# A hand-synchronised two-layer CIN tower with gathered embeddings, rotated field products, split-precision matmuls and a three-layer top network

A Trainium2 kernel in raw Bass, reviewed for correctness before it was run.

## The reference

~~~python
import numpy as np
import jax
import jax.numpy as jnp
def _softmax(x, axis=-1):
    return jax.nn.softmax(x, axis=axis)
def _gelu(x):
    return jax.nn.gelu(x, approximate=True)
def _silu(x):
    return jax.nn.silu(x)
def _sigmoid(x):
    return jax.nn.sigmoid(x)
def _layernorm(x, axis=-1, eps=1e-05):
    m = jnp.mean(x, axis=axis, keepdims=True)
    v = jnp.var(x, axis=axis, keepdims=True)
    return (x - m) / jnp.sqrt(v + eps)
def _scatter_add(tgt, idx, src, axis=0):
    return tgt.at[idx].add(src)
def _segment_sum(src, seg, n):
    return jax.ops.segment_sum(src, seg, n)
kernel_name = 'mk_dlrm_tower_d1_rec_r8_3b42af'
def setup_inputs(seed: int=0):
    np.random.seed(seed)
    _w = jnp.asarray
    def _rec_inputs():
        import jax
        import jax.numpy as jnp
        _tk = jax.random.key(seed)
        dense_ctx = jax.random.normal(jax.random.fold_in(_tk, 190), (512, 16), jnp.float32)
        ids = jnp.stack([jax.random.randint(jax.random.fold_in(_tk, 200 + f), (512,), 0, v, jnp.int32) for f, v in enumerate([1000, 1250, 1000, 1250, 12500, 12500, 1000, 125000, 1250, 125000, 125000, 12500, 1000, 12500, 1250, 12500, 12500, 1250, 1250, 1250, 1000, 1000, 12500, 1250, 1250, 1000, 1250, 1250, 1250, 1250, 1000, 1000])], axis=1)
        tbl_0 = 0.05 * jax.random.normal(jax.random.fold_in(_tk, 500 + 0), (1000, 64), jnp.float32)
        tbl_1 = 0.05 * jax.random.normal(jax.random.fold_in(_tk, 500 + 1), (1250, 64), jnp.float32)
        tbl_2 = 0.05 * jax.random.normal(jax.random.fold_in(_tk, 500 + 2), (1000, 64), jnp.float32)
        tbl_3 = 0.05 * jax.random.normal(jax.random.fold_in(_tk, 500 + 3), (1250, 64), jnp.float32)
        tbl_4 = 0.05 * jax.random.normal(jax.random.fold_in(_tk, 500 + 4), (12500, 64), jnp.float32)
        tbl_5 = 0.05 * jax.random.normal(jax.random.fold_in(_tk, 500 + 5), (12500, 64), jnp.float32)
        tbl_6 = 0.05 * jax.random.normal(jax.random.fold_in(_tk, 500 + 6), (1000, 64), jnp.float32)
        tbl_7 = 0.05 * jax.random.normal(jax.random.fold_in(_tk, 500 + 7), (125000, 64), jnp.float32)
        tbl_8 = 0.05 * jax.random.normal(jax.random.fold_in(_tk, 500 + 8), (1250, 64), jnp.float32)
        tbl_9 = 0.05 * jax.random.normal(jax.random.fold_in(_tk, 500 + 9), (125000, 64), jnp.float32)
        tbl_10 = 0.05 * jax.random.normal(jax.random.fold_in(_tk, 500 + 10), (125000, 64), jnp.float32)
        tbl_11 = 0.05 * jax.random.normal(jax.random.fold_in(_tk, 500 + 11), (12500, 64), jnp.float32)
        tbl_12 = 0.05 * jax.random.normal(jax.random.fold_in(_tk, 500 + 12), (1000, 64), jnp.float32)
        tbl_13 = 0.05 * jax.random.normal(jax.random.fold_in(_tk, 500 + 13), (12500, 64), jnp.float32)
        tbl_14 = 0.05 * jax.random.normal(jax.random.fold_in(_tk, 500 + 14), (1250, 64), jnp.float32)
        tbl_15 = 0.05 * jax.random.normal(jax.random.fold_in(_tk, 500 + 15), (12500, 64), jnp.float32)
        tbl_16 = 0.05 * jax.random.normal(jax.random.fold_in(_tk, 500 + 16), (12500, 64), jnp.float32)
        tbl_17 = 0.05 * jax.random.normal(jax.random.fold_in(_tk, 500 + 17), (1250, 64), jnp.float32)
        tbl_18 = 0.05 * jax.random.normal(jax.random.fold_in(_tk, 500 + 18), (1250, 64), jnp.float32)
        tbl_19 = 0.05 * jax.random.normal(jax.random.fold_in(_tk, 500 + 19), (1250, 64), jnp.float32)
        tbl_20 = 0.05 * jax.random.normal(jax.random.fold_in(_tk, 500 + 20), (1000, 64), jnp.float32)
        tbl_21 = 0.05 * jax.random.normal(jax.random.fold_in(_tk, 500 + 21), (1000, 64), jnp.float32)
        tbl_22 = 0.05 * jax.random.normal(jax.random.fold_in(_tk, 500 + 22), (12500, 64), jnp.float32)
        tbl_23 = 0.05 * jax.random.normal(jax.random.fold_in(_tk, 500 + 23), (1250, 64), jnp.float32)
        tbl_24 = 0.05 * jax.random.normal(jax.random.fold_in(_tk, 500 + 24), (1250, 64), jnp.float32)
        tbl_25 = 0.05 * jax.random.normal(jax.random.fold_in(_tk, 500 + 25), (1000, 64), jnp.float32)
        tbl_26 = 0.05 * jax.random.normal(jax.random.fold_in(_tk, 500 + 26), (1250, 64), jnp.float32)
        tbl_27 = 0.05 * jax.random.normal(jax.random.fold_in(_tk, 500 + 27), (1250, 64), jnp.float32)
        tbl_28 = 0.05 * jax.random.normal(jax.random.fold_in(_tk, 500 + 28), (1250, 64), jnp.float32)
        tbl_29 = 0.05 * jax.random.normal(jax.random.fold_in(_tk, 500 + 29), (1250, 64), jnp.float32)
        tbl_30 = 0.05 * jax.random.normal(jax.random.fold_in(_tk, 500 + 30), (1000, 64), jnp.float32)
        tbl_31 = 0.05 * jax.random.normal(jax.random.fold_in(_tk, 500 + 31), (1000, 64), jnp.float32)
        _rk = jax.random.fold_in(_tk, 7)
        W_top1 = 0.0693375 * jax.random.normal(jax.random.fold_in(_tk, 801), (208, 512), jnp.float32)
        W_top2 = 0.0441942 * jax.random.normal(jax.random.fold_in(_tk, 802), (512, 256), jnp.float32)
        W_top3 = 0.0625 * jax.random.normal(jax.random.fold_in(_tk, 803), (256, 1), jnp.float32)
        b_top1 = jnp.zeros((512,), jnp.float32)
        b_top2 = jnp.zeros((256,), jnp.float32)
        return (dense_ctx, ids, tbl_0, tbl_1, tbl_2, tbl_3, tbl_4, tbl_5, tbl_6, tbl_7, tbl_8, tbl_9, tbl_10, tbl_11, tbl_12, tbl_13, tbl_14, tbl_15, tbl_16, tbl_17, tbl_18, tbl_19, tbl_20, tbl_21, tbl_22, tbl_23, tbl_24, tbl_25, tbl_26, tbl_27, tbl_28, tbl_29, tbl_30, tbl_31, W_top1, b_top1, W_top2, b_top2, W_top3)
    dense_ctx, ids, tbl_0, tbl_1, tbl_2, tbl_3, tbl_4, tbl_5, tbl_6, tbl_7, tbl_8, tbl_9, tbl_10, tbl_11, tbl_12, tbl_13, tbl_14, tbl_15, tbl_16, tbl_17, tbl_18, tbl_19, tbl_20, tbl_21, tbl_22, tbl_23, tbl_24, tbl_25, tbl_26, tbl_27, tbl_28, tbl_29, tbl_30, tbl_31, W_top1, b_top1, W_top2, b_top2, W_top3 = _rec_inputs()
    def _L0_rec_setup():
        import jax, jax.numpy as jnp
        import numpy as np
        F0 = 32
        D = 64
        B = 256
        def _cin_layer(h, h0, W, b):
            Hn = h.shape[1]
            Mn = h0.shape[1]
            Wr = W.reshape(W.shape[0], Hn, Mn)
            x = jnp.einsum('bhd,bmd,ohm->bod', h, h0, Wr) + b[None, :, None]
            return jax.nn.relu(x)
        key = jax.random.key(seed)
        k1, k2, k3 = jax.random.split(key, 3)
        inputs = jax.random.normal(k1, (B, F0, D), dtype=jnp.float32)
        W1 = jax.random.normal(k2, (128, F0 * F0), dtype=jnp.float32) * (1.0 / np.sqrt(F0 * F0))
        b1 = jnp.zeros((128,), dtype=jnp.float32)
        W2 = jax.random.normal(k3, (128, 64 * F0), dtype=jnp.float32) * (1.0 / np.sqrt(64 * F0))
        b2 = jnp.zeros((128,), dtype=jnp.float32)
        return {'inputs': inputs, 'W1': W1, 'b1': b1, 'W2': W2, 'b2': b2}
    _L0_rec_all = _L0_rec_setup()
    _L0_rec_in = {k: v for k, v in _L0_rec_all.items() if k in ('W1', 'b1', 'W2', 'b2')}
    del _L0_rec_all
    return {'dense_ctx': dense_ctx, 'ids': ids, 'tbl_0': tbl_0, 'tbl_1': tbl_1, 'tbl_2': tbl_2, 'tbl_3': tbl_3, 'tbl_4': tbl_4, 'tbl_5': tbl_5, 'tbl_6': tbl_6, 'tbl_7': tbl_7, 'tbl_8': tbl_8, 'tbl_9': tbl_9, 'tbl_10': tbl_10, 'tbl_11': tbl_11, 'tbl_12': tbl_12, 'tbl_13': tbl_13, 'tbl_14': tbl_14, 'tbl_15': tbl_15, 'tbl_16': tbl_16, 'tbl_17': tbl_17, 'tbl_18': tbl_18, 'tbl_19': tbl_19, 'tbl_20': tbl_20, 'tbl_21': tbl_21, 'tbl_22': tbl_22, 'tbl_23': tbl_23, 'tbl_24': tbl_24, 'tbl_25': tbl_25, 'tbl_26': tbl_26, 'tbl_27': tbl_27, 'tbl_28': tbl_28, 'tbl_29': tbl_29, 'tbl_30': tbl_30, 'tbl_31': tbl_31, 'W_top1': W_top1, 'b_top1': b_top1, 'W_top2': W_top2, 'b_top2': b_top2, 'W_top3': W_top3, 'L0_rec_W1': _L0_rec_in['W1'], 'L0_rec_b1': _L0_rec_in['b1'], 'L0_rec_W2': _L0_rec_in['W2'], 'L0_rec_b2': _L0_rec_in['b2']}
def reference(dense_ctx, ids, tbl_0, tbl_1, tbl_2, tbl_3, tbl_4, tbl_5, tbl_6, tbl_7, tbl_8, tbl_9, tbl_10, tbl_11, tbl_12, tbl_13, tbl_14, tbl_15, tbl_16, tbl_17, tbl_18, tbl_19, tbl_20, tbl_21, tbl_22, tbl_23, tbl_24, tbl_25, tbl_26, tbl_27, tbl_28, tbl_29, tbl_30, tbl_31, W_top1, b_top1, W_top2, b_top2, W_top3, L0_rec_W1, L0_rec_b1, L0_rec_W2, L0_rec_b2):
    import jax
    import jax.numpy as jnp
    def _L0_rec_ref(inputs, W1, b1, W2, b2):
        import jax, jax.numpy as jnp
        import numpy as np
        F0 = 32
        D = 64
        B = 256
        def _cin_layer(h, h0, W, b):
            Hn = h.shape[1]
            Mn = h0.shape[1]
            Wr = W.reshape(W.shape[0], Hn, Mn)
            x = jnp.einsum('bhd,bmd,ohm->bod', h, h0, Wr) + b[None, :, None]
            return jax.nn.relu(x)
        h0 = inputs
        x1 = _cin_layer(h0, h0, W1, b1)
        next_hidden = x1[:, :64]
        direct1 = x1[:, 64:]
        direct2 = _cin_layer(next_hidden, h0, W2, b2)
        result = jnp.concatenate([direct1, direct2], axis=1)
        return jnp.sum(result, axis=-1)
    e = jnp.stack([tbl_0[ids[:, 0]], tbl_1[ids[:, 1]], tbl_2[ids[:, 2]], tbl_3[ids[:, 3]], tbl_4[ids[:, 4]], tbl_5[ids[:, 5]], tbl_6[ids[:, 6]], tbl_7[ids[:, 7]], tbl_8[ids[:, 8]], tbl_9[ids[:, 9]], tbl_10[ids[:, 10]], tbl_11[ids[:, 11]], tbl_12[ids[:, 12]], tbl_13[ids[:, 13]], tbl_14[ids[:, 14]], tbl_15[ids[:, 15]], tbl_16[ids[:, 16]], tbl_17[ids[:, 17]], tbl_18[ids[:, 18]], tbl_19[ids[:, 19]], tbl_20[ids[:, 20]], tbl_21[ids[:, 21]], tbl_22[ids[:, 22]], tbl_23[ids[:, 23]], tbl_24[ids[:, 24]], tbl_25[ids[:, 25]], tbl_26[ids[:, 26]], tbl_27[ids[:, 27]], tbl_28[ids[:, 28]], tbl_29[ids[:, 29]], tbl_30[ids[:, 30]], tbl_31[ids[:, 31]]], axis=1)
    z = _L0_rec_ref(e, L0_rec_W1, L0_rec_b1, L0_rec_W2, L0_rec_b2)
    z = z.reshape(z.shape[0], -1)
    h = jnp.concatenate([z, dense_ctx], axis=1)
    h = jnp.maximum(h @ W_top1 + b_top1, 0.0)
    h = jnp.maximum(h @ W_top2 + b_top2, 0.0)
    y = h @ W_top3
    return y
_drawn_inputs = setup_inputs
def setup_inputs(seed=0):
    import zlib
    import numpy as np
    out = dict(_drawn_inputs(seed))
    spreads = {'b_top1': (0.0, 2.0),
     'b_top2': (0.0, 2.0),
     'L0_rec_b1': (0.0, 0.322),
     'L0_rec_b2': (0.0, 0.686)}
    factors = {'tbl_0': 8.0,
     'tbl_1': 8.0,
     'tbl_2': 8.0,
     'tbl_3': 8.0,
     'tbl_4': 8.0,
     'tbl_5': 8.0,
     'tbl_6': 8.0,
     'tbl_7': 8.0,
     'tbl_8': 8.0,
     'tbl_9': 8.0,
     'tbl_10': 8.0,
     'tbl_11': 8.0,
     'tbl_12': 8.0,
     'tbl_13': 8.0,
     'tbl_14': 8.0,
     'tbl_15': 8.0,
     'tbl_16': 8.0,
     'tbl_17': 8.0,
     'tbl_18': 8.0,
     'tbl_19': 8.0,
     'tbl_20': 8.0,
     'tbl_21': 8.0,
     'tbl_22': 8.0,
     'tbl_23': 8.0,
     'tbl_24': 8.0,
     'tbl_25': 8.0,
     'tbl_26': 8.0,
     'tbl_27': 8.0,
     'tbl_28': 8.0,
     'tbl_29': 8.0,
     'tbl_30': 8.0,
     'tbl_31': 8.0,
     'L0_rec_W1': 8.0,
     'L0_rec_W2': 8.0,
     'dense_ctx': 8.0}
    for name, (base, spread) in spreads.items():
        noise = np.random.default_rng([zlib.crc32(name.encode()), seed]).standard_normal(out[name].shape)
        drawn = base * np.exp(spread * noise) if base else spread * noise
        out[name] = jnp.asarray(drawn.astype(out[name].dtype))
    for name, factor in factors.items():
        out[name] = (out[name] * factor).astype(out[name].dtype)
    return out
~~~

## The kernel

A first version; none has passed the check yet.

The kernel gathers 32 embeddings per sample, writes each 16-sample tile twice in a row to DRAM, and reads it back at rotated row offsets, so that elementwise products of partitions cover every field pair. Layer 1 folds symmetric pairs into 16 rotations, plus rotation 16 handled in float32r high and low parts. Layer 2 runs 16 chunks, four of them as three float32r matmuls in place of fp32. All five engines are pipelined over 32 tiles with counting semaphores, and a small dense network ends the run.

~~~python
import concourse.bass as bass
from concourse import mybir
from contextlib import ExitStack
BATCH, FIELDS, DIM = 512, 32, 64
HIDDEN, DIRECT1, OUT2 = 64, 64, 128
DENSE, TOP1, TOP2 = 16, 512, 256
P = 128
QUAD = 32
BANK = 512
SAMPLES = 16
COLS = SAMPLES * DIM
TILES = BATCH // SAMPLES
PER_GATHER = P // FIELDS
GATHERS = SAMPLES // PER_GATHER
ROTS = FIELDS * HIDDEN // P // 2
CHUNKS1 = 4
CHUNKS2 = 2 * ROTS
SCRATCH_ROWS = 2 * FIELDS
SPLIT2 = (2, 5, 8, 11)
LAG = 2
PLAIN_PER_TILE = CHUNKS1 + CHUNKS2 - len(SPLIT2)
PLAIN_SLOTS = 8
PRODUCT_SLOTS = 2
PART_SLOTS = 4
assert (2 * PLAIN_PER_TILE) % PLAIN_SLOTS == 0
assert (2 * len(SPLIT2)) % PART_SLOTS == 0 and (2 * len(SPLIT2)) % PRODUCT_SLOTS == 0
assert CHUNKS2 - 1 not in SPLIT2
def cin_tower(nc, tables, ids, bases, w1a, w1b, w1c, b1, w2, b2, dense_t, wa, wb, bt1, wt2, bt2, wt3, y):
    F32, F32R, I32 = mybir.dt.float32, mybir.dt.float32r, mybir.dt.int32
    ALU, ACT, AX = mybir.AluOpType, mybir.ActivationFunctionType, mybir.AxisListType
    ctx = ExitStack()
    with ctx:
        def sb(name, shape, dt=F32):
            return ctx.enter_context(nc.sbuf_tensor(name, shape, dt))
        def ps(name, shape):
            return ctx.enter_context(nc.psum_tensor(name, shape, F32))
        def sem(name):
            return ctx.enter_context(nc.semaphore(name))
        scratch = nc.dram_tensor("embedded", [TILES, SCRATCH_ROWS, COLS], F32, kind="Internal").ap()
        ids_sb = sb("ids_sb", [P, TILES * GATHERS], I32)
        bases_sb = sb("bases_sb", [P, TILES * GATHERS], I32)
        rows_sb = sb("rows_sb", [P, TILES * GATHERS], I32)
        rows_now = sb("rows_now", [P, 2, GATHERS], I32)
        fetched = sb("fetched", [P, 2, GATHERS * DIM])
        unrot = sb("unrot", [P, COLS])
        rot16 = sb("rot16", [P, COLS])
        rot = sb("rot", [P, 2, ROTS, COLS])
        plain = sb("plain", [P, PLAIN_SLOTS, COLS])
        product = sb("product", [P, PRODUCT_SLOTS, COLS])
        part_hi = sb("part_hi", [P, PART_SLOTS, COLS], F32R)
        part_lo = sb("part_lo", [P, PART_SLOTS, COLS], F32R)
        mid_product = sb("mid_product", [P, COLS])
        middle = sb("middle", [P, COLS], F32R)
        hid = sb("hid", [P, 2, 2, COLS])
        dir1 = sb("dir1", [P, COLS])
        dir2 = sb("dir2", [P, COLS])
        w1_sb = sb("w1_sb", [P, CHUNKS1, P])
        w1c_sb = sb("w1c_sb", [P, P])
        w1c_parts = sb("w1c_parts", [P, P], F32R)
        w2_sb = sb("w2_sb", [P, CHUNKS2, P])
        w2_hi = sb("w2_hi", [P, len(SPLIT2), P], F32R)
        w2_lo = sb("w2_lo", [P, len(SPLIT2), P], F32R)
        b1_sb = sb("b1_sb", [P, 1])
        b2_sb = sb("b2_sb", [P, 1])
        za = sb("za", [P, BATCH])
        zb = sb("zb", [P, BATCH])
        wa_sb = sb("wa_sb", [P, TOP1])
        wb_sb = sb("wb_sb", [P, TOP1])
        bt1_sb = sb("bt1_sb", [P, TOP1 // P])
        wt2_sb = sb("wt2_sb", [P, TOP1 // P, TOP2])
        bt2_sb = sb("bt2_sb", [P, TOP2 // P])
        wt3_sb = sb("wt3_sb", [P, TOP2 // P])
        w1b_sb = plain[:, PLAIN_SLOTS - 1, 0:CHUNKS1 * P].rearrange("p (j o) -> p j o", o=P)
        top1 = plain[:, 0:2, :].rearrange("p a c -> p (a c)").rearrange("p (u b) -> p u b", u=TOP1 // P)
        top2 = plain[:, 2, :].rearrange("p (u b) -> p u b", u=TOP2 // P)
        y_sb = plain[0:1, 3, 0:BATCH]
        acc1 = ps("acc1", [P, 2, COLS])
        acc2 = ps("acc2", [P, 2, COLS])
        ids_loaded = sem("ids_loaded")
        rows_ready = sem("rows_ready")
        rows_taken = sem("rows_taken")
        waits_passed = sem("waits_passed")
        fetch_done = [sem(f"fetch_done{i}") for i in range(2)]
        spread_done = [sem(f"spread_done{i}") for i in range(2)]
        rot_a_loaded = [sem(f"rot_a_loaded{i}") for i in range(2)]
        rot_b_loaded = [sem(f"rot_b_loaded{i}") for i in range(2)]
        w1_loaded = sem("w1_loaded")
        w2_loaded = sem("w2_loaded")
        top_loaded = sem("top_loaded")
        w1_ready = sem("w1_ready")
        w1c_rounded = sem("w1c_rounded")
        w2_rounded = sem("w2_rounded")
        w2_ready = sem("w2_ready")
        plain_ready = sem("plain_ready")
        plain_free = sem("plain_free")
        mid_product_ready = sem("mid_product_ready")
        mid_hi_ready = sem("mid_hi_ready")
        middle_ready = sem("middle_ready")
        product_ready = sem("product_ready")
        hi_ready = sem("hi_ready")
        lo_ready = sem("lo_ready")
        parts_free = sem("parts_free")
        acc1_done = sem("acc1_done")
        hid_ready = sem("hid_ready")
        dir1_ready = sem("dir1_ready")
        dir1_free = sem("dir1_free")
        dir2_ready = sem("dir2_ready")
        dir2_free = sem("dir2_free")
        sums_ready = sem("sums_ready")
        top1_done = sem("top1_done")
        top1_ready = sem("top1_ready")
        top2_done = sem("top2_done")
        top2_ready = sem("top2_ready")
        top3_done = sem("top3_done")
        y_ready = sem("y_ready")
        y_stored = sem("y_stored")
        N1, N2 = CHUNKS1, CHUNKS2 - len(SPLIT2)
        S2 = len(SPLIT2)
        def plain_before1(t):
            return 0 if isinstance(t, int) and t == 0 else t * (N1 + N2) - N2
        def plain_before2(t, last=False):
            return t * (N1 + N2) + (1 if last else 2) * N1
        def layer2_plain_upto(c):
            return sum(x not in SPLIT2 for x in range(c + 1))
        def slot_plain1(par, first):
            return 0 if first else (par * (N1 + N2) - N2) % PLAIN_SLOTS
        def slot_plain2(par, last):
            return (par * (N1 + N2) + (1 if last else 2) * N1) % PLAIN_SLOTS
        def chunk_made(eng, t, c, last=False):
            if c in SPLIT2:
                eng.wait_ge(product_ready, S2 * t + SPLIT2.index(c) + 1)
            else:
                eng.wait_ge(plain_ready, plain_before2(t, last) + layer2_plain_upto(c))
        block = ctx.enter_context(nc.Block())
        @block.gpsimd
        def _(pool):
            pool.wait_ge(ids_loaded, 32)
            nc.gpsimd.tensor_tensor(rows_sb[:], ids_sb[:], bases_sb[:], ALU.add).then_inc(rows_ready, 1)
            pool.wait_ge(rows_ready, 1)
            def fetch(t, par, turn):
                if not (isinstance(turn, int) and turn == 0):
                    pool.wait_ge(spread_done[par], 32 * turn)
                    pool.sem_inc(waits_passed, 1)
                nc.gpsimd.tensor_copy(rows_now[:, par, :], rows_sb[:, bass.ds(t * GATHERS, GATHERS)]).then_inc(rows_taken, 1)
                pool.wait_ge(rows_taken, t + 1)
                pool.sem_inc(waits_passed, 1)
                for g in range(GATHERS):
                    nc.gpsimd.indirect_dma_start(
                        out=fetched[:, par, g * DIM:(g + 1) * DIM], out_offset=None, in_=tables,
                        in_offset=bass.IndirectOffsetOnAxis(ap=rows_now[:, par, g:g + 1], axis=0),
                    ).then_inc(fetch_done[par], 16)
            fetch(0, 0, 0)
            fetch(1, 1, 0)
            with pool.Fori(1, TILES // 2) as i:
                for par in range(2):
                    fetch(2 * i + par, par, i)
        @block.sync
        def _(sp):
            sp.dma_start(ids_sb[:], ids).then_inc(ids_loaded, 16)
            sp.dma_start(bases_sb[:], bases).then_inc(ids_loaded, 16)
            def spread(t, par, turn):
                sp.wait_ge(fetch_done[par], 16 * GATHERS * (turn + 1))
                for half in range(2):
                    dst = scratch[bass.ds(t, 1), half * FIELDS:(half + 1) * FIELDS, :]
                    sp.dma_start(dst.rearrange("o m (s c) -> (o m) s c", s=PER_GATHER),
                                 fetched[:, par, :]).then_inc(spread_done[par], 16)
            def rotated(t, first_row, quad_step):
                rows = scratch[bass.ds(t, 1), first_row:first_row + FIELDS, :].rearrange("o m c -> (o m) c")
                return bass.AP(tensor=rows.tensor, offset=rows.offset,
                               ap=[[quad_step * COLS, P // QUAD], [COLS, QUAD], [1, COLS]])
            def load(t, par, turn):
                again = not (isinstance(turn, int) and turn == 0)
                sp.wait_ge(spread_done[par], 32 * (turn + 1))
                if not (isinstance(t, int) and t == 0):
                    sp.wait_ge(plain_ready, plain_before1(t - 1) + N1)
                sp.dma_start(rot16[:], rotated(t, 16, 0)).then_inc(rot_a_loaded[par], 16)
                sp.dma_start(unrot[:], rotated(t, 0, 0)).then_inc(rot_a_loaded[par], 16)
                for j in range(ROTS):
                    if again:
                        chunk_made(sp, t - 2, 2 * j + 1)
                    sp.dma_start(rot[:, par, j, :], rotated(t, 4 * j, 1)).then_inc(
                        (rot_a_loaded if j < CHUNKS1 else rot_b_loaded)[par], 16)
            spread(0, 0, 0)
            load(0, 0, 0)
            spread(1, 1, 0)
            load(1, 1, 0)
            spread(2, 0, 1)
            load(2, 0, 1)
            with sp.Fori(1, TILES // 2 - 1) as i:
                spread(2 * i + 1, 1, i)
                load(2 * i + 1, 1, i)
                spread(2 * i + 2, 0, i + 1)
                load(2 * i + 2, 0, i + 1)
            spread(TILES - 1, 1, TILES // 2 - 1)
            load(TILES - 1, 1, TILES // 2 - 1)
            sp.wait_ge(y_ready, 1)
            sp.dma_start(y, y_sb).then_inc(y_stored, 16)
            sp.wait_ge(y_stored, 16)
        @block.vector
        def _(dve):
            dve.wait_ge(w1_loaded, 64)
            nc.vector.tensor_tensor(w1_sb[:], w1_sb[:], w1b_sb, ALU.add).then_inc(w1_ready, 1)
            dve.wait_ge(w1c_rounded, 1)
            for q in (1, 3):
                at = slice(q * QUAD, (q + 1) * QUAD)
                nc.vector.tensor_tensor(w1c_parts[at, :], w1c_sb[at, :], w1c_parts[at, :].bitcast(F32),
                                        ALU.subtract).then_inc(w1_ready, 1)
            def split_weights():
                for k, c in enumerate(SPLIT2):
                    dve.wait_ge(w2_rounded, k + 1)
                    nc.vector.tensor_tensor(w2_lo[:, k, :], w2_sb[:, c, :], w2_hi[:, k, :].bitcast(F32),
                                            ALU.subtract).then_inc(w2_ready, 1)
            def layer1(t, par, turn, first=False):
                n, n_at = plain_before1(t), slot_plain1(par, first)
                dve.wait_ge(rot_a_loaded[par], 16 * (2 + CHUNKS1) * (turn + 1))
                if not first:
                    dve.wait_ge(middle_ready, t)
                nc.vector.tensor_tensor(mid_product[:], unrot[:], rot16[:],
                                        ALU.mult).then_inc(mid_product_ready, 1)
                for j in range(CHUNKS1):
                    dve.wait_ge(plain_free, n + j + 1)
                    nc.vector.tensor_tensor(plain[:, (n_at + j) % PLAIN_SLOTS, :], unrot[:],
                                            rot[:, par, j, :], ALU.mult).then_inc(plain_ready, 1)
                    if j == CHUNKS1 - 1:
                        dve.wait_ge(mid_hi_ready, t + 1)
                        at = slice(P // 2, P)
                        nc.vector.tensor_tensor(middle[at, :], mid_product[at, :], middle[at, :].bitcast(F32),
                                                ALU.subtract).then_inc(middle_ready, 1)
            def sum1(t):
                dve.wait_ge(dir1_ready, t + 1)
                nc.vector.tensor_reduce(za[P // 2:P, bass.ds(t * SAMPLES, SAMPLES)],
                                        dir1[P // 2:P, :].rearrange("p (s d) -> p s d", d=DIM),
                                        AX.X, ALU.add).then_inc(dir1_free, 1)
            def sum2(t):
                dve.wait_ge(dir2_ready, t + 1)
                nc.vector.tensor_reduce(zb[:, bass.ds(t * SAMPLES, SAMPLES)],
                                        dir2[:].rearrange("p (s d) -> p s d", d=DIM),
                                        AX.X, ALU.add).then_inc(dir2_free, 1)
            def layer2(t, par, turn, first=False, last=False):
                n, s = plain_before2(t, last), S2 * t
                n_at, s_at = slot_plain2(par, last), S2 * par
                np_ = 0
                dve.wait_ge(hid_ready, t + 1)
                for c in range(CHUNKS2 + LAG):
                    if c < CHUNKS2:
                        j, arr = c // 2, c % 2
                        if j == CHUNKS1 and arr == 0:
                            dve.wait_ge(rot_b_loaded[par], 16 * (ROTS - CHUNKS1) * (turn + 1))
                        if c in SPLIT2:
                            k = SPLIT2.index(c)
                            out, ready = product[:, (s_at + k) % PRODUCT_SLOTS, :], product_ready
                        else:
                            dve.wait_ge(plain_free, n + np_ + 1)
                            out, ready = plain[:, (n_at + np_) % PLAIN_SLOTS, :], plain_ready
                            np_ += 1
                        nc.vector.tensor_tensor(out, hid[:, par, arr, :], rot[:, par, j, :],
                                                ALU.mult).then_inc(ready, 1)
                    if c - LAG in SPLIT2:
                        k = SPLIT2.index(c - LAG)
                        dve.wait_ge(hi_ready, s + k + 1)
                        nc.vector.tensor_tensor(part_lo[:, (s_at + k) % PART_SLOTS, :],
                                                product[:, (s_at + k) % PRODUCT_SLOTS, :],
                                                part_hi[:, (s_at + k) % PART_SLOTS, :].bitcast(F32),
                                                ALU.subtract).then_inc(lo_ready, 1)
                    if c == 2 and not first:
                        sum2(t - 1)
                    if c == 10 and first:
                        sum1(0)
                    if c == CHUNKS2 - 1 and not last:
                        sum1(t + 1)
            layer1(0, 0, 0, first=True)
            split_weights()
            layer1(1, 1, 0)
            layer2(0, 0, 0, first=True)
            with dve.Fori(0, TILES // 2 - 1) as i:
                layer1(2 * i + 2, 0, i + 1)
                layer2(2 * i + 1, 1, i)
                layer1(2 * i + 3, 1, i + 1)
                layer2(2 * i + 2, 0, i + 1)
            layer2(TILES - 1, 1, TILES // 2 - 1, last=True)
            sum2(TILES - 1)
            dve.wait_ge(dir1_free, 1 + TILES)
            dve.wait_ge(dir2_free, 1 + TILES)
            dve.sem_inc(sums_ready, 1)
        @block.scalar
        def _(act):
            act.dma_start(w1_sb[:], w1a).then_inc(w1_loaded, 16)
            act.dma_start(w1b_sb, w1b).then_inc(w1_loaded, 16)
            act.dma_start(w1c_sb[:], w1c).then_inc(w1_loaded, 16)
            act.dma_start(b1_sb[:], b1).then_inc(w1_loaded, 16)
            act.dma_start(w2_sb[:], w2).then_inc(w2_loaded, 16)
            act.dma_start(b2_sb[:], b2).then_inc(w2_loaded, 16)
            act.dma_start(za[0:P // 2, :], dense_t).then_inc(top_loaded, 16)
            act.dma_start(wa_sb[:], wa).then_inc(top_loaded, 16)
            act.dma_start(wb_sb[:], wb).then_inc(top_loaded, 16)
            act.dma_start(bt1_sb[:], bt1).then_inc(top_loaded, 16)
            act.dma_start(wt2_sb[:], wt2).then_inc(top_loaded, 16)
            act.dma_start(bt2_sb[:], bt2).then_inc(top_loaded, 16)
            act.dma_start(wt3_sb[:], wt3).then_inc(top_loaded, 16)
            act.sem_inc(dir1_free, 1)
            act.sem_inc(dir2_free, 1)
            act.wait_ge(w1_loaded, 64)
            nc.scalar.activation(w1c_parts[:], w1c_sb[:], ACT.Copy).then_inc(w1c_rounded, 1)
            act.wait_ge(w2_loaded, 32)
            for k, c in enumerate(SPLIT2):
                nc.scalar.activation(w2_hi[:, k, :], w2_sb[:, c, :], ACT.Copy).then_inc(w2_rounded, 1)
            def round1(t, first=False):
                act.wait_ge(mid_product_ready, t + 1)
                if not first:
                    act.wait_ge(acc1_done, t)
                nc.scalar.activation(middle[:], mid_product[:], ACT.Copy).then_inc(mid_hi_ready, 1)
            def hidden_rows(t, par, part, fresh=False):
                if part == 0:
                    act.wait_ge(acc1_done, t + 1)
                    if not fresh:
                        chunk_made(act, t - 2, CHUNKS2 - 1)
                    moves = ((0, 0, 64, 0), (0, 64, 64, 0))
                elif part == 1:
                    moves = ((32, 0, 32, 1), (0, 32, 32, 1))
                else:
                    moves = ((32, 64, 32, 1), (0, 96, 32, 1))
                for src, dst, rows, arr in moves:
                    done = nc.scalar.activation(hid[dst:dst + rows, par, arr, :], acc1[src:src + rows, par, :],
                                                ACT.Relu, bias=b1_sb[src:src + rows, :])
                if part == 2:
                    done.then_inc(hid_ready, 1)
            def direct_rows1(t, par):
                act.wait_ge(dir1_free, t + 1)
                nc.scalar.activation(dir1[64:128, :], acc1[64:128, par, :], ACT.Relu,
                                     bias=b1_sb[64:128, :]).then_inc(dir1_ready, 1)
            def direct_rows2(t, par, last=False):
                act.wait_ge(plain_free, PLAIN_SLOTS + plain_before2(t, last) + N2)
                act.wait_ge(dir2_free, t + 1)
                nc.scalar.activation(dir2[:], acc2[:, par, :], ACT.Relu, bias=b2_sb[:]).then_inc(dir2_ready, 1)
            def round2(t, par, k):
                n = S2 * t + k
                act.wait_ge(product_ready, n + 1)
                act.wait_ge(parts_free, n + 1)
                nc.scalar.activation(part_hi[:, (S2 * par + k) % PART_SLOTS, :],
                                     product[:, (S2 * par + k) % PRODUCT_SLOTS, :], ACT.Copy).then_inc(hi_ready, 1)
            def step(t, par, first=False, last=False):
                if not last:
                    round1(t + 1)
                for k in range(S2):
                    if k == 1 and not first:
                        direct_rows2(t - 1, 1 - par)
                    round2(t, par, k)
                    if k == S2 - 2 and not last:
                        hidden_rows(t + 1, 1 - par, 0, fresh=first)
                        direct_rows1(t + 1, 1 - par)
                if not last:
                    hidden_rows(t + 1, 1 - par, 1)
                    hidden_rows(t + 1, 1 - par, 2)
            round1(0, first=True)
            for part in range(3):
                hidden_rows(0, 0, part, fresh=True)
            direct_rows1(0, 0)
            step(0, 0, first=True)
            with act.Fori(0, TILES // 2 - 1) as i:
                step(2 * i + 1, 1)
                step(2 * i + 2, 0)
            step(TILES - 1, 1, last=True)
            direct_rows2(TILES - 1, 1, last=True)
            for u in range(TOP1 // P):
                act.wait_ge(top1_done, u + 1)
                if u == 0:
                    act.wait_ge(top_loaded, 112)
                nc.scalar.activation(top1[:, u, :], acc1[:, u // 2, (u % 2) * BANK:(u % 2 + 1) * BANK], ACT.Relu,
                                     bias=bt1_sb[:, u:u + 1]).then_inc(top1_ready, 1)
            for u in range(TOP2 // P):
                act.wait_ge(top2_done, u + 1)
                nc.scalar.activation(top2[:, u, :], acc2[:, 0, u * BANK:(u + 1) * BANK], ACT.Relu,
                                     bias=bt2_sb[:, u:u + 1]).then_inc(top2_ready, 1)
            act.wait_ge(top3_done, 1)
            nc.scalar.activation(y_sb, acc2[0:1, 1, 0:BANK], ACT.Copy).then_inc(y_ready, 1)
        @block.tensor
        def _(pe):
            pe.sem_inc(plain_free, PLAIN_SLOTS)
            pe.sem_inc(parts_free, PART_SLOTS)
            banks = [slice(b * BANK, (b + 1) * BANK) for b in range(COLS // BANK)]
            def layer1(t, par, first=False):
                n, n_at = plain_before1(t), slot_plain1(par, first)
                if not (isinstance(t, int) and t < 2):
                    pe.wait_ge(hid_ready, t - 1)
                    pe.wait_ge(dir1_ready, t - 1)
                for j in range(CHUNKS1):
                    pe.wait_ge(plain_ready, n + j + 1)
                    for at in banks:
                        done = nc.tensor.matmul(acc1[:, par, at], w1_sb[:, j, :],
                                                plain[:, (n_at + j) % PLAIN_SLOTS, at],
                                                start=(j == 0), stop=False)
                    done.then_inc(plain_free, 1)
                pe.wait_ge(middle_ready, t + 1)
                for at in banks:
                    done = nc.tensor.matmul(acc1[:, par, at], w1c_parts[:], middle[:, at], start=False, stop=True)
                done.then_inc(acc1_done, 1)
            def layer2(t, par, last=False):
                n, s = plain_before2(t, last), S2 * t
                n_at, s_at = slot_plain2(par, last), S2 * par
                np_ = 0
                if not (isinstance(t, int) and t < 2):
                    pe.wait_ge(dir2_ready, t - 1)
                for c in range(CHUNKS2):
                    if c in SPLIT2:
                        k = SPLIT2.index(c)
                        slot = (s_at + k) % PART_SLOTS
                        pe.wait_ge(lo_ready, s + k + 1)
                        for w, parts in ((w2_hi, part_hi), (w2_hi, part_lo), (w2_lo, part_hi)):
                            for at in banks:
                                done = nc.tensor.matmul(acc2[:, par, at], w[:, k, :], parts[:, slot, at],
                                                        start=False, stop=False)
                        done.then_inc(parts_free, 1)
                    else:
                        pe.wait_ge(plain_ready, n + np_ + 1)
                        for at in banks:
                            done = nc.tensor.matmul(acc2[:, par, at], w2_sb[:, c, :],
                                                    plain[:, (n_at + np_) % PLAIN_SLOTS, at],
                                                    start=(c == 0), stop=(c == CHUNKS2 - 1))
                        np_ += 1
                        done.then_inc(plain_free, 1)
            pe.wait_ge(w1_ready, 3)
            layer1(0, 0, first=True)
            layer1(1, 1)
            pe.wait_ge(w2_ready, S2)
            layer2(0, 0)
            with pe.Fori(0, TILES // 2 - 1) as i:
                layer1(2 * i + 2, 0)
                layer2(2 * i + 1, 1)
                layer1(2 * i + 3, 1)
                layer2(2 * i + 2, 0)
            layer2(TILES - 1, 1, last=True)
            pe.wait_ge(top_loaded, 112)
            pe.wait_ge(sums_ready, 1)
            for u in range(TOP1 // P):
                at = slice(u * P, (u + 1) * P)
                out = acc1[:, u // 2, (u % 2) * BANK:(u % 2 + 1) * BANK]
                nc.tensor.matmul(out, wa_sb[:, at], za[:], start=True, stop=False)
                nc.tensor.matmul(out, wb_sb[:, at], zb[:], start=False, stop=True).then_inc(top1_done, 1)
            for u in range(TOP1 // P):
                pe.wait_ge(top1_ready, u + 1)
                for v in range(TOP2 // P):
                    done = nc.tensor.matmul(acc2[:, 0, v * BANK:(v + 1) * BANK], wt2_sb[:, u, v * P:(v + 1) * P],
                                            top1[:, u, :], start=(u == 0), stop=(u == TOP1 // P - 1))
                    if u == TOP1 // P - 1:
                        done.then_inc(top2_done, 1)
            for u in range(TOP2 // P):
                pe.wait_ge(top2_ready, u + 1)
                done = nc.tensor.matmul(acc2[0:1, 1, 0:BANK], wt3_sb[:, u:u + 1], top2[:, u, :],
                                        start=(u == 0), stop=(u == TOP2 // P - 1))
            done.then_inc(top3_done, 1)
def kernel(**inputs):
    import numpy as np
    import concourse.bacc as bacc
    from concourse import mybir as mb
    from concourse.bass_utils import run_bass_kernel_spmd as run
    x = {name: np.asarray(a) for name, a in inputs.items()}
    tables = [x[f"tbl_{f}"] for f in range(FIELDS)]
    starts = np.concatenate([[0], np.cumsum([t.shape[0] for t in tables])[:-1]]).astype(np.int32)
    ids = x["ids"].reshape(TILES, PER_GATHER, GATHERS, FIELDS).transpose(3, 1, 0, 2).reshape(P, -1)
    bases = np.broadcast_to(starts[:, None, None], (FIELDS, PER_GATHER, TILES * GATHERS)).reshape(P, -1)
    q, p = np.repeat(np.arange(4), QUAD), np.tile(np.arange(QUAD), 4)
    other = (p[:, None] + 4 * np.arange(ROTS)[None, :] + q[:, None]) % FIELDS
    w1 = x["L0_rec_W1"].reshape(P, FIELDS, FIELDS)
    w1a = w1[:, p[:, None], other[:, :CHUNKS1]].transpose(1, 2, 0)
    w1b = w1[:, other[:, :CHUNKS1], p[:, None]].transpose(1, 2, 0).copy()
    w1b[0:QUAD, 0, :] = 0
    w1c = w1[:, p, (p + 16) % FIELDS].T
    w2 = x["L0_rec_W2"].reshape(P, HIDDEN, FIELDS)
    arr = np.arange(2)[None, None, :]
    hidden = p[:, None, None] + QUAD * ((q[:, None, None] + arr) % 2) + 0 * other[:, :, None]
    w2 = w2[:, hidden, other[:, :, None] + 0 * arr].reshape(P, P, CHUNKS2).transpose(1, 2, 0)
    top = x["W_top1"]
    cin = DIRECT1 + OUT2
    gap = np.zeros((P // 2 - DENSE, TOP1), np.float32)
    dense_t = np.concatenate([x["dense_ctx"].T, np.zeros((P // 2 - DENSE, BATCH), np.float32)])
    laid = {
        "tables": np.concatenate(tables),
        "ids": ids,
        "bases": bases,
        "w1a": w1a,
        "w1b": w1b,
        "w1c": w1c,
        "b1": x["L0_rec_b1"].reshape(P, 1),
        "w2": w2,
        "b2": x["L0_rec_b2"].reshape(P, 1),
        "dense_t": dense_t,
        "wa": np.concatenate([top[cin:], gap, top[:DIRECT1]]),
        "wb": top[DIRECT1:cin],
        "bt1": x["b_top1"].reshape(-1, P).T,
        "wt2": x["W_top2"].reshape(-1, P, TOP2).transpose(1, 0, 2),
        "bt2": x["b_top2"].reshape(-1, P).T,
        "wt3": x["W_top3"].reshape(-1, P).T,
    }
    nc = bacc.Bacc("TRN2", target_bir_lowering=False, num_devices=1)
    arrays, args = {}, []
    for name, a in laid.items():
        a = np.ascontiguousarray(a)
        arrays[f"in_{name}"] = a
        args.append(nc.dram_tensor(f"in_{name}", a.shape, mb.dt.from_np(a.dtype), kind="ExternalInput").ap())
    out = nc.dram_tensor("out_y", (1, BATCH), mb.dt.float32, kind="ExternalOutput").ap()
    cin_tower(nc, *args, out)
    r = run(nc, [arrays], core_ids=[0])
    return r.results[0]["out_y"].reshape(BATCH, 1)
~~~

## The check

The check is the build for the chip, then a run in the instruction-level simulator with its race detector on. The run must end, and the outputs must be finite and agree with the reference within bounds. The ways it can end:

A. it passes
B. a data race: two accesses to the same memory (SBUF, PSUM or DRAM) that nothing orders, a PSUM bank conflict among them
C. a semaphore race: a wait that different increments can meet, or an increment or clear that is not ordered with a wait and can change what the wait sees
D. deadlock or hang: instructions wait on each other for ever, whether the build finds the cycle, the simulator stops, or the run times out
E. NaN or inf turns up in an output or on the way
F. wrong values: finite, but they differ from the reference by more than the check allows
G. a read of memory that was never written or still holds another tile's data, or an access out of bounds
H. the build refuses the kernel: no space, an operand or instruction that the hardware rules do not allow, or a check of the builder such as low-precision accumulation
I. the chip stops the program with an error

## The review, before the run

**Counts.** DVE and PE both run layer1(0), layer1(1), layer2(0), then layer1(t+1), layer2(t). Before layer1(t) there are 4t + 12(t-1) = 16t-12 plain products, which matches `plain_before1`. Before layer2(t) there are 16t+8, or 16t+4 for the last tile, which matches `plain_before2`. Modulo 8 the slots are 4, 0 and 4, as the slot helpers return. `plain_free` starts at 8, so waiting for index+1 proves the slot's previous user was read. The last total is 500+12 = 512, as `direct_rows2(..., last=True)` expects.

**Split chunks.** Products are made at c = 2, 5, 8, 11 and their low parts at iterations 4, 7, 10, 13. A product slot returns two products later, after its low part was formed, and that step waited on `hi_ready`. ACT waits `parts_free >= n+1` (initial 4) before `part_hi`; `part_lo` inherits this through `hi_ready`. Safe.

**middle and mid_product.** DVE waits `middle_ready >= t`, which implies ACT's round of t-1. ACT waits `acc1_done >= t` before overwriting `middle`. Safe.

**rot, unrot, rot16.** `load(t)` waits for all of layer1(t-1)'s plain products before replacing `unrot` and `rot16`. It waits `chunk_made(sp, t - 2, 2 * j + 1)` before each `rot` slice. Chunks 5 and 11 use `product_ready >= 4(t-2)+2` and `+4`, which is right. `rot_a_loaded` receives 96 per turn and `rot_b_loaded` 64. The next turn's increments sit behind waits that follow DVE's own wait, so no increment can stand in for another.

**Gather.** `fetch_done` receives 64 per turn and `spread_done` 32. `rows_now` and `fetched` are reused only after `spread_done[par] >= 32 * turn`. `waits_passed` has no waiter.

**hid, acc1, acc2, dir.** `hidden_rows` waits for chunk 15 of t-2. PE waits `hid_ready` and `dir1_ready >= t-1` for `acc1`, and `dir2_ready >= t-1` for `acc2`. The two parities occupy separate banks, all eight are used, and DVE never touches PSUM. `dir1_free` and `dir2_free` start at 1 and end at 33. ACT's initial increment precedes the ready signal that releases DVE's first one.

**Deadlock.** The tightest cycle is `sum2(t-1)` at c = 2. ACT first needs product 0, already issued, then PE's end of layer2(t-1), whose operands are all made. In the first tile `direct_rows1(1)` needs `sum1(0)` at c = 10, while DVE needs only `round2(0,2)` before that. `sum1(t+1)` at c = 15 follows ACT's work after k = 2. All close.

**Tail.** `sums_ready` follows all reductions and, through `hid_ready`, all hidden reads. `top1`, `top2` and `y_sb` alias plain slots already consumed. `w1b_sb` in slot 7 is read by DVE's first instruction, and DVE's own later write there follows its wait on `mid_hi_ready`, which ACT raises only after waiting for DVE's `mid_product_ready`. `top_loaded` reaches 7×16 = 112.

**Layout.** The gather's partition is field×4+s and its column is s·256+g·64+d, which is sample order. Rotated rows reach 28+3+31 = 62 < 64. Rotations 1–15 take both weight orders, rotation 0 one, and rotation 16 covers all p. The four quadrants of `w1c_parts` against `middle` give hi·hi, lo·hi, hi·lo and lo·lo. The `hid` copies match `(q + arr) % 2`. Dense, gap and direct rows match `wa`. `za` is written in full.

**Space.** The SBUF sum is about 211,650 bytes per partition. The Trainium skill's SBUF page gives about 208 KiB usable (212,992), so it fits by roughly 1.3 KiB.

**Numerics.** Layer 2 drops only lo·lo; the rest is fp32. DVE input pairs start in equal quadrants.

**Least trust.** The DMAs pair differently shaped patterns: `rotated` is (4, 32, 1024) into a (128, 1024) tile, and `spread` sends (128, 256) into (32, 4, 256). Element counts agree, and the SBUF side keeps its partitions in dim 0, as the skill's DMA page requires. The build must accept the unequal shapes and the loop-dependent `rows.offset`. Second is order carried by one late increment, such as the six activations behind `hid_ready`, which relies on in-order completion.

A 0.70, B 0.07, C 0.04, D 0.04, E 0.01, F 0.04, G 0.02, H 0.07, I 0.01

Forecast: A

## The result

The version passed the check.

## Why

The pass is the only run shown, and no run leaves a part out. Every slip named below is worked out from the code (not run).

**Ring of plain products.** DVE and PE visit the same sequence: layer1(0), layer1(1), layer2(0), then layer1(t+1) and layer2(t). The counts before each are 16t-12 for layer 1 (0 for tile 0), and 16t+8 for layer 2, or 16t+4 for the last tile. `slot_plain1` and `slot_plain2` agree with these modulo 8. With eight starting credits, `dve.wait_ge(plain_free, n + np_ + 1)` proves that the slot's previous product was consumed. Without the `last` case, the final tile's waits would count four products that nobody makes.

**End and start of layer 2.** `direct_rows2` finds the end of layer 2 by a count of plain chunks, which split chunks do not raise. That count marks the end of `acc2` because chunk 15 is plain, and `assert CHUNKS2 - 1 not in SPLIT2` guards it. Were chunk 15 split, the count would be met before that chunk's matmuls. Chunk 0 must be plain too, since split matmuls always use `start=False`. No assert guards this; the value `(2, 5, 8, 11)` satisfies it.

**The DVE/ACT handshake.** In the body of DVE's chunk loop the multiply comes before `if c == 2 and not first: sum2(t - 1)`. On ACT, `round2(t, par, 0)` comes before `direct_rows2(t - 1, 1 - par)`. Product 0 of the tile is chunk 2, so it is issued before DVE waits on `dir2_ready`. With `sum2` at c = 1, DVE would wait for a `dir2` that ACT writes only after `round2`, while `round2` waited for the product DVE had not reached.

**Rotations.** `chunk_made(sp, t - 2, 2 * j + 1)` holds each `rot` slice until its last reader is done. For j = 2 and j = 5 that reader is a split chunk, so the helper switches to `product_ready`. `unrot` and `rot16` have single buffers, held by `sp.wait_ge(plain_ready, plain_before1(t - 1) + N1)`. The `mid_product` multiply that reads both comes earlier on DVE, so the same count covers it.

**In-place rounding.** ACT writes `middle`, DVE replaces its upper half after `mid_hi_ready`, and PE reads it after `middle_ready`. ACT's next write waits on `acc1_done`. Since `w1c_parts` holds low parts in quadrants 1 and 3, one K=128 matmul sums all four part products.

**PSUM.** `acc1` and `acc2` fill all eight banks, and the parities keep PE and ACT apart. For tile t, PE reuses `acc1` only after `hid_ready` and `dir1_ready` reach t-1, and `acc2` only after `dir2_ready` does; the tail waits on `sums_ready`. In the tail the interleaved top2 groups lie in different banks, so neither `start` disturbs the other.

**The bare increment.** `dve.sem_inc(sums_ready, 1)` is not attached to a reduction. The Trainium skill's PSUM page says a sequencer-only increment can fire while engine work is still running. The two waits just before it, on `dir1_free` and `dir2_free` at `1 + TILES`, require all 64 reductions to have finished. Without them PE could read the last tile's columns of `zb` too early; the last write to `za` comes before products that PE has already waited for.

**Layout.** Field-by-four-plus-s partitions put the columns in sample order. The largest rotated row is 28+3+31 = 62, inside the doubled 64 rows. The four `moves` in parts 1 and 2 match `(q + arr) % 2` in the weights.

**Not settled.** The error margin is not shown, nor whether all three float32r products per split chunk are needed. `waits_passed` has no waiter, and the pass does not say whether its increments matter.

## On a chip

The pass leaves open how the chip rounds float32r operands, and so the real error; nothing shown settles this. Every accumulation group opens with `start=True` in its own bank, so leftover `has_written` bits should not matter on a chip, by the skill's PSUM page. Wherever a VectorE operation has two SBUF tensor inputs, they start in the same quadrant, as its VectorE page asks.

## The review in hindsight

The forecast of A was right. The deciding steps were the count of plain products over all tiles, including the shorter last one, and the deadlock pass that placed `sum2(t-1)` after product 0 was issued. The second has no slack: moving that call one iteration earlier would close a cycle. The kernel also fitted, as the space estimate said; the pass shows no byte count, and the declared shapes add up to 211,528 bytes before any padding, against about 208 KiB.

The place given the least trust, the DMAs with unequal pattern shapes and a loop-dependent `rows.offset`, was accepted by the build. The second doubt, several activations behind one late `hid_ready` increment, raised no race in the simulator.

There are two gaps. The review checked the split slots but did not say that chunk 0 must be plain for `start=(c == 0)` to open `acc2`, a condition no assert holds. It also said that `sums_ready` follows all reductions without quoting the two waits that make it so, although the increment is a bare `sem_inc`. Neither changes the outcome.

## What to carry to other kernels

When one counter stands for the end of a whole accumulation, check that the last chunk really raises that counter and that the first chunk really opens the group, under every value of the list that picks a different path. In a two-way pipeline, write both engines' steps in code order and ask whether each wait comes after the instruction its partner needs. Where a semaphore is raised by a bare sequencer increment, look for waits just before it that prove the engine work is complete.
